# Second-query attention scaling and residual add moved from the Vector engine to ScalarE and GpSimd for the chunks before the last

A Trainium2 kernel in raw Bass, reviewed for correctness before it was run.

## The reference

~~~python
import numpy as np
import jax
import jax.numpy as jnp
def _softmax(x, axis=-1):
    return jax.nn.softmax(x, axis=axis)
def _gelu(x):
    return jax.nn.gelu(x, approximate=True)
def _silu(x):
    return jax.nn.silu(x)
def _sigmoid(x):
    return jax.nn.sigmoid(x)
def _layernorm(x, axis=-1, eps=1e-05):
    m = jnp.mean(x, axis=axis, keepdims=True)
    v = jnp.var(x, axis=axis, keepdims=True)
    return (x - m) / jnp.sqrt(v + eps)
def _scatter_add(tgt, idx, src, axis=0):
    return tgt.at[idx].add(src)
def _segment_sum(src, seg, n):
    return jax.ops.segment_sum(src, seg, n)
kernel_name = 'mk_prb_d1_jaxref_r8_69f707'
def setup_inputs(seed: int=0):
    np.random.seed(seed)
    _w = jnp.asarray
    def _L0_attn_setup():
        import jax, jax.numpy as jnp
        import numpy as np
        B, S, D = (8, 256, 128)
        EPS = 1e-07
        def _loc_weights(steps):
            idx = jnp.arange(steps)
            location = jnp.abs(idx[None, :] - idx[:, None]).astype(jnp.float32)
            lw = 1.0 / (location + EPS) * (location != 0).astype(jnp.float32)
            return lw
        key = jax.random.key(seed)
        kx, kw = jax.random.split(key)
        x = jax.random.normal(kx, (B, S, D), dtype=jnp.float32)
        limit = float(np.sqrt(6.0 / (D + D)))
        W = jax.random.uniform(kw, (D, D), dtype=jnp.float32, minval=-limit, maxval=limit)
        b = jnp.zeros((D,), dtype=jnp.float32)
        return {'x': x, 'W': W, 'b': b}
    _L0_attn_in = _L0_attn_setup()
    def _L0_ffn_setup():
        import jax, jax.numpy as jnp
        import numpy as np
        BS, SLEN, DIM = (1, 256, 128)
        NUM_EXPERTS, TOP_K = (8, 2)
        HID = 176
        def _masked_grouped_mm(x, w, onehot):
            g = jnp.einsum('tk,gnk->tgn', x, w, preferred_element_type=jnp.float32)
            return jnp.einsum('tgn,tg->tn', g, onehot)
        def moe_forward(x, gate_w, expert_bias, w_up, w_down, shared_w_up, shared_w_down):
            bs, slen, dim = x.shape
            xf = x.reshape(-1, dim)
            scores = jax.nn.sigmoid((xf @ gate_w.T).astype(jnp.float32))
            biased = scores + expert_bias
            _, sel = jax.lax.top_k(biased, TOP_K)
            top_scores = jnp.take_along_axis(scores, sel, axis=-1)
            flat_sel = sel.reshape(-1)
            counts = jnp.bincount(flat_sel, length=NUM_EXPERTS)
            order = jnp.argsort(flat_sel, stable=True)
            scores_sorted = top_scores.reshape(-1)[order]
            token_ids = order // TOP_K
            routed_in = (xf[token_ids] * scores_sorted[:, None]).astype(x.dtype)
            seg = jnp.repeat(jnp.arange(NUM_EXPERTS), counts, total_repeat_length=flat_sel.shape[0])
            onehot = jax.nn.one_hot(seg, NUM_EXPERTS, dtype=jnp.float32)
            h = _masked_grouped_mm(routed_in.astype(jnp.bfloat16), w_up.astype(jnp.bfloat16), onehot)
            h = jnp.square(jax.nn.relu(h.astype(jnp.bfloat16)))
            routed_out = _masked_grouped_mm(h.astype(jnp.bfloat16), w_down.astype(jnp.bfloat16), onehot)
            routed_out = routed_out.astype(jnp.bfloat16).astype(x.dtype)
            hs = jnp.square(jax.nn.relu(xf @ shared_w_up.T))
            shared_out = hs @ shared_w_down.T
            combined = jnp.zeros((flat_sel.shape[0], dim), routed_out.dtype).at[order].set(routed_out)
            out = combined.reshape(-1, TOP_K, dim).sum(axis=1) + shared_out
            return out.reshape(bs, slen, dim)
        key = jax.random.key(seed)
        k = jax.random.split(key, 6)
        s = 0.02
        return {'x': jax.random.normal(k[0], (BS, SLEN, DIM), jnp.float32), 'gate_w': jax.random.normal(k[1], (NUM_EXPERTS, DIM), jnp.float32) * s, 'expert_bias': jnp.zeros((NUM_EXPERTS,), jnp.float32), 'w_up': jax.random.normal(k[2], (NUM_EXPERTS, HID, DIM), jnp.float32) * s, 'w_down': jax.random.normal(k[3], (NUM_EXPERTS, DIM, HID), jnp.float32) * s, 'shared_w_up': jax.random.normal(k[4], (HID, DIM), jnp.float32) * s, 'shared_w_down': jax.random.normal(k[5], (DIM, HID), jnp.float32) * s}
    _L0_ffn_in = _L0_ffn_setup()
    _d = {'L0_attn_x': _L0_attn_in['x'], 'L0_attn_W': _L0_attn_in['W'], 'L0_attn_b': _L0_attn_in['b'], 'L0_ffn_gate_w': _L0_ffn_in['gate_w'], 'L0_ffn_expert_bias': _L0_ffn_in['expert_bias'], 'L0_ffn_w_up': _L0_ffn_in['w_up'], 'L0_ffn_w_down': _L0_ffn_in['w_down'], 'L0_ffn_shared_w_up': _L0_ffn_in['shared_w_up'], 'L0_ffn_shared_w_down': _L0_ffn_in['shared_w_down']}
    _x0 = _d['L0_attn_x']
    _d['L0_attn_x'] = jax.random.normal(jax.random.fold_in(jax.random.key(seed), 1), (16, 256, 128), dtype=_x0.dtype)
    del _x0
    return _d
def reference(L0_attn_x, L0_attn_W, L0_attn_b, L0_ffn_gate_w, L0_ffn_expert_bias, L0_ffn_w_up, L0_ffn_w_down, L0_ffn_shared_w_up, L0_ffn_shared_w_down):
    def _L0_attn_ref(x, W, b):
        import jax, jax.numpy as jnp
        import numpy as np
        B, S, D = (8, 256, 128)
        EPS = 1e-07
        def _loc_weights(steps):
            idx = jnp.arange(steps)
            location = jnp.abs(idx[None, :] - idx[:, None]).astype(jnp.float32)
            lw = 1.0 / (location + EPS) * (location != 0).astype(jnp.float32)
            return lw
        steps = x.shape[1]
        x_tran = jnp.matmul(x, W) + b
        weights = jnp.einsum('bsd,btd->bst', x_tran, x)
        lw = _loc_weights(steps)
        weights = jnp.exp(jnp.tanh(weights * lw))
        off_diag = 1.0 - jnp.eye(steps, dtype=weights.dtype)
        weights = weights * off_diag
        weights = weights / (jnp.sum(weights, axis=-1, keepdims=True) + EPS)
        return jnp.matmul(weights, x)
    def _L0_ffn_ref(x, gate_w, expert_bias, w_up, w_down, shared_w_up, shared_w_down):
        import jax, jax.numpy as jnp
        import numpy as np
        BS, SLEN, DIM = (1, 256, 128)
        NUM_EXPERTS, TOP_K = (8, 2)
        HID = 176
        def _masked_grouped_mm(x, w, onehot):
            g = jnp.einsum('tk,gnk->tgn', x, w, preferred_element_type=jnp.float32)
            return jnp.einsum('tgn,tg->tn', g, onehot)
        def moe_forward(x, gate_w, expert_bias, w_up, w_down, shared_w_up, shared_w_down):
            bs, slen, dim = x.shape
            xf = x.reshape(-1, dim)
            scores = jax.nn.sigmoid((xf @ gate_w.T).astype(jnp.float32))
            biased = scores + expert_bias
            _, sel = jax.lax.top_k(biased, TOP_K)
            top_scores = jnp.take_along_axis(scores, sel, axis=-1)
            flat_sel = sel.reshape(-1)
            counts = jnp.bincount(flat_sel, length=NUM_EXPERTS)
            order = jnp.argsort(flat_sel, stable=True)
            scores_sorted = top_scores.reshape(-1)[order]
            token_ids = order // TOP_K
            routed_in = (xf[token_ids] * scores_sorted[:, None]).astype(x.dtype)
            seg = jnp.repeat(jnp.arange(NUM_EXPERTS), counts, total_repeat_length=flat_sel.shape[0])
            onehot = jax.nn.one_hot(seg, NUM_EXPERTS, dtype=jnp.float32)
            h = _masked_grouped_mm(routed_in.astype(jnp.bfloat16), w_up.astype(jnp.bfloat16), onehot)
            h = jnp.square(jax.nn.relu(h.astype(jnp.bfloat16)))
            routed_out = _masked_grouped_mm(h.astype(jnp.bfloat16), w_down.astype(jnp.bfloat16), onehot)
            routed_out = routed_out.astype(jnp.bfloat16).astype(x.dtype)
            hs = jnp.square(jax.nn.relu(xf @ shared_w_up.T))
            shared_out = hs @ shared_w_down.T
            combined = jnp.zeros((flat_sel.shape[0], dim), routed_out.dtype).at[order].set(routed_out)
            out = combined.reshape(-1, TOP_K, dim).sum(axis=1) + shared_out
            return out.reshape(bs, slen, dim)
        return moe_forward(x, gate_w, expert_bias, w_up, w_down, shared_w_up, shared_w_down)
    x = L0_attn_x
    xn = _layernorm(x, axis=-1)
    x = x + _L0_attn_ref(xn, L0_attn_W, L0_attn_b) + _L0_ffn_ref(xn, L0_ffn_gate_w, L0_ffn_expert_bias, L0_ffn_w_up, L0_ffn_w_down, L0_ffn_shared_w_up, L0_ffn_shared_w_down)
    return x
_drawn_inputs = setup_inputs
def setup_inputs(seed=0):
    import zlib
    import numpy as np
    out = dict(_drawn_inputs(seed))
    spreads = {'L0_attn_b': (0.0, 0.8), 'L0_ffn_expert_bias': (0.0, 0.8)}
    factors = {'L0_ffn_gate_w': 8.0,
     'L0_ffn_w_up': 8.0,
     'L0_ffn_w_down': 8.0,
     'L0_ffn_shared_w_up': 3.717,
     'L0_ffn_shared_w_down': 3.457}
    for name, (base, spread) in spreads.items():
        noise = np.random.default_rng([zlib.crc32(name.encode()), seed]).standard_normal(out[name].shape)
        drawn = base * np.exp(spread * noise) if base else spread * noise
        out[name] = jnp.asarray(drawn.astype(out[name].dtype))
    for name, factor in factors.items():
        out[name] = (out[name] * factor).astype(out[name].dtype)
    return out
~~~

## The kernel before

This version passed the check below.

Parts that the change does not touch are left out, as marked.

~~~python
from contextlib import ExitStack
import concourse.bass as bass
from concourse import mybir
ALU = mybir.AluOpType
ACT = mybir.ActivationFunctionType
F32 = mybir.dt.float32
BF16 = mybir.dt.bfloat16
U16 = mybir.dt.uint16
I32 = mybir.dt.int32
U32 = mybir.dt.uint32
P = 128
D = 128
S = 256
E = 8
HID = 176
TAIL = HID - P
NH = E * HID
KT = NH // P
Q = 2
TILES = 4
CH = TILES * P
LN_EPS = 1e-5
ATT_EPS = 1e-7
W_AT, REST_AT, B_AT, EB_AT, EARLY = 0, D, D + 64, D + 65, D + 65 + E
SUP_AT, SDOWN_AT, STAIL_AT, LATE = 0, P, P + D, P + D + D
def moe_attention_kernel(nc, x, early, late, up, down, out):
    NCH = x.shape[0]
    with ExitStack() as ctx:
        def sb(name, shape, dt=F32):
            return ctx.enter_context(nc.sbuf_tensor(name, shape, dt))
        def ps(name, shape, dt=F32):
            return ctx.enter_context(nc.psum_tensor(name, shape, dt))
        def sem(name):
            return ctx.enter_context(nc.semaphore(name))
# ... lines 35 to 49 left out
        inv_dist = sb("inv_dist", [P, 2 * P])
        decay = sb("decay", [P, 4 * P])
        minus_half = sb("minus_half", [P, TILES])
        eps = sb("eps", [P, 1])
        std = sb("std", [P, TILES])
        unused = sb("unused", [P, 2])
        x_sb = sb("x_sb", [P, NCH, TILES, D])
        stats = sb("stats", [P, 2, TILES, 6])
        meanvar = sb("meanvar", [P, 2, TILES, 2])
        var_eps = sb("var_eps", [P, TILES])
        neg_mean = sb("neg_mean", [P, 2, TILES])
        rstd = sb("rstd", [P, 2, TILES])
        xn = sb("xn", [P, NCH, TILES, D + 2])
        xnT = sb("xnT", [P, 4, CH])
        xnTb = sb("xnTb", [P, 4, CH], BF16)
        planes = sb("planes", [P, 2, 2, TILES, D], U16)
        planesT = sb("planesT", [P, 2, 2, CH], U16)
        projT = sb("projT", [P, 2, CH])
        weighted = sb("weighted", [P, 2, Q, 2 * S])
        probs = sb("probs", [P, 2, Q, 2 * S])
        rowsum = sb("rowsum", [P, Q, 2])
        rownorm = sb("rownorm", [P, Q, 2])
        scaled = sb("scaled", [P, 2, 2, D])
        resid = sb("resid", [P, 2, TILES, D])
        final = sb("final", [P, NCH, TILES, D])
        gate_sign = sb("gate_sign", [P, 1])
        expneg = sb("expneg", [P, S])
        onep = sb("onep", [P, TILES, E])
        scores = sb("scores", [P, TILES, E])
        biased = sb("biased", [P, TILES, 2 * E])
        top8 = sb("top8", [P, TILES, E])
        pair = sb("pair", [P, TILES, E])
        marked = sb("marked", [P, TILES, 2 * E])
        hot = sb("hot", [P, TILES, E])
        gates = sb("gates", [P, 2, TILES, E])
        gated = sb("gated", [P, TILES, NH], BF16)
        hidden = sb("hidden", [P, TILES, NH], BF16)
        hiddenT = sb("hiddenT", [P, 2, TILES, KT, P], BF16)
        srelu = sb("srelu", [P, 2, CH])
        shidden = sb("shidden", [P, 2, CH])
        rest_relu = sb("rest_relu", [P, 2, S])
        rest_hidden = sb("rest_hidden", [P, 4, S])
        h_ps = ps("h_ps", [P, 3 * CH])
        dots_ps = ps("dots", [P, CH])
        small = ps("small", [P, CH])
        side = ps("side", [P, CH])
        out_ps = ps("out_ps", [P, 2 * CH])
# ... lines 97 to 120 left out
        tanh_done, exp_done, masked = sem("tanh_done"), sem("exp_done"), sem("masked")
        attn_made, attn_step, attn_taken = sem("attn_made"), sem("attn_step"), sem("attn_taken")
        attn_scaled, first_resid = sem("attn_scaled"), sem("first_resid")
        pool_squared = sem("pool_squared")
        second_scaled, second_resid = sem("second_scaled"), sem("second_resid")
        topk_step, gates_ready = sem("topk_step"), sem("gates_ready")
        h_made, h_taken, squared = sem("h_made"), sem("h_taken"), sem("squared")
# ... lines 128 to 134 left out
        sup_made, sup_taken, sup_squared = sem("sup_made"), sem("sup_taken"), sem("sup_squared")
        out_made, sdown_made, final_ready, stored = sem("out_made"), sem("sdown_made"), sem("final_ready"), sem("stored")
        WARM = 10
        HALF = NH // 2
        PARTS = ((0, 4), (4, 8), (8, KT))
        K = 2
        LOGITS = 64 + E
        BY_DMA = (2, 4, 5, 6, 7)
        MARK = 2.0 ** 127
        def wait(engine, s, value):
            if value > 0:
                engine.wait_ge(s, value)
        def exp_bank(c):
            return small[:, S:2 * S] if c else out_ps[:, CH:CH + S]
        def proj_bank(c):
            return small if c > 1 else side
        def attend_bank(c, q):
            return out_ps[:, CH:2 * CH] if c == 0 and q == 1 else side[:, :]
        LAST = NCH - 1
# ... lines 154 to 192 left out
        def _(sp):
            def load_x(c):
                sp.dma_start(x_sb[:, c, :, :].rearrange("p t d -> p (t d)"), x[c, :, :]).then_inc(x_loaded[c], 16)
            def turn(c, t):
                if c == 0 and t == TILES - 1:
# ... lines 198 to 200 left out
                if c == LAST and t == TILES - 2:
                    sp.wait_ge(third_half_squared, 1)
                wait(sp, out_made, TILES * (c - 2) + t + 1)
                sp.dma_start_transpose(hiddenT[:, c % 2, t, :, :], hidden[:, t, :]).then_inc(hT_loaded[c % 2][t], 16)
            def turn_planes(c):
                sp.wait_ge(planes_split, merges(c))
                wait(sp, xT_merged, merges(c) - 2)
                sp.dma_start_transpose(
                    planesT[:, plane_slot(c), :, :].rearrange("p h (t n) -> p (h t) n", n=P),
                    planes[:, plane_slot(c), :, :, :].rearrange("p h t d -> p (h t d)")
                ).then_inc(planes_turned[plane_slot(c)], 16)
            def store_last(h):
                sp.wait_ge(final_ready, 2 * LAST + h + 1)
                sp.dma_start(out[LAST, :, 2 * h * D:(2 * h + 2) * D],
                             final[:, LAST, 2 * h:2 * h + 2, :].rearrange("p t d -> p (t d)")).then_inc(stored, 16)
            def store_tile(t):
                sp.wait_ge(final_ready, 2 * LAST + TILES - t + 1)
                sp.dma_start(out[LAST, :, t * D:(t + 1) * D], final[:, LAST, t, :]).then_inc(stored, 16)
            def store(c):
                sp.wait_ge(final_ready, 2 * (c + 1))
                sp.dma_start(out[c, :, :], final[:, c, :, :].rearrange("p t d -> p (t d)")).then_inc(stored, 16)
            sp.dma_start(x_sb[:, 0, 0:2, :].rearrange("p t d -> p (t d)"), x[0, :, 0:2 * D]).then_inc(x_first[0], 16)
            load_x(1)
            load_x(2)
# ... lines 225 to 245 left out
        def _(pool):
# ... lines 247 to 253 left out
            def rsqrt(c):
                wait(pool, rstd_ready, c - 1)
                pool.wait_ge(stats_ready, c + 1)
                g.tensor_scalar(var_eps[:, :], meanvar[:, c % 2, :, 1], LN_EPS, 1.0, ALU.add, ALU.mult
                                ).then_inc(rstd_step, 1)
                g.tensor_scalar(neg_mean[:, c % 2, :], meanvar[:, c % 2, :, 0], -1.0, 0.0, ALU.mult, ALU.add
                                ).then_inc(rstd_step, 1)
                pool.wait_ge(rstd_step, 2 * c)
# ... lines 262 to 268 left out
            def normalize(c, at=0, to=TILES):
                pool.wait_ge(rstd_ready, c)
                for t in range(at, to):
                    g.tensor_scalar(xn[:, c, t, 0:D], x_sb[:, c, t, :], neg_mean[:, c % 2, t:t + 1],
                                    rstd[:, c % 2, t:t + 1], ALU.add, ALU.mult).then_inc(xn_ready, 1)
            def normalize_fourth():
                t = TILES - 1
                pool.wait_ge(first_rstd, 1)
                g.tensor_scalar(xn[:, 0, t, 0:D], x_sb[:, 0, t, :], meanvar[:, 0, t, 0:1],
                                rstd[:, 0, t:t + 1], ALU.subtract, ALU.mult).then_inc(fourth_xn_ready, 1)
            def make_gates(c):
                pool.wait_ge(marks_set, c + 1)
                g.tensor_scalar(hot[:, :, :], marked[:, :, 0:E], MARK, None, ALU.is_equal).then_inc(hot_step, 1)
                pool.wait_ge(hot_step, c)
                wait(pool, h_taken, TILES * (c - 1))
                g.tensor_tensor(gates[:, c % 2, :, :], hot[:, :, :], scores[:, :, :], ALU.mult).then_inc(gates_ready, 1)
            def finish_decay():
# ... lines 286 to 290 left out
            def split(c):
                pool.wait_ge(xn_ready, xns(c, TILES - 1))
                wait(pool, planes_turned[plane_slot(c)], planes_count(c) - 16)
                g.tensor_copy(planes[:, plane_slot(c), :, :, :],
                              xn[:, c, :, 0:D].bitcast(U16).rearrange("p t (d h) -> p h t d", h=2)
                              ).then_inc(planes_split, 1)
            def merge(c):
                pool.wait_ge(planes_turned[plane_slot(c)], planes_count(c))
                wait(pool, sup_made, c - 3)
                wait(pool, dots_made, Q * (c - 3))
                wait(pool, xTb_ready, c - 3)
                g.tensor_copy(xnT[:, c % 4, :].bitcast(U16).rearrange("p (n h) -> p h n", h=2),
                              planesT[:, plane_slot(c), :, :]).then_inc(xT_merged, 1)
            def narrow(c):
                if c not in BY_DMA:
                    pool.wait_ge(xT_taken, taken(c))
                else:
                    pool.wait_ge(xT_merged, merges(c))
                if c == 0:
                    pool.wait_ge(first_half_taken, 1)
                wait(pool, h_made, TILES * (c - 3))
                g.tensor_copy(xnTb[:, c % 4, :], xnT[:, c % 4, :]).then_inc(xTb_ready, 1)
            def mask(c, q):
                pool.wait_ge(exp_done, Q * c + q + 1)
                own = probs[:, c % 2, q, :].rearrange("p (n s) -> p n s", s=P)[:, 0:4:3, :]
                g.affine_select(out=own, in_=own, compare_op=ALU.not_equal, fill=0.0, base=0,
                                pattern=[[0, 2], [-1, P]], channel_multiplier=1).then_inc(masked, 1)
            def square_shared(c):
                pool.wait_ge(sup_taken, c + 1)
                wait(pool, sdown_made, c - 1)
                g.tensor_tensor(shidden[:, c % 2, :], srelu[:, c % 2, :], srelu[:, c % 2, :], ALU.mult
                                ).then_inc(sup_squared, 1)
            def add_x(c):
                pool.wait_ge(attn_scaled, c + 1)
                wait(pool, final_ready, 2 * (c - 1))
                g.tensor_tensor(resid[:, c % 2, 0:2, :], scaled[:, c % 2, :, :], x_sb[:, c, 0:2, :], ALU.add
                                ).then_inc(first_resid, 1)
            def add_second_x():
                pool.wait_ge(second_scaled, 1)
                g.tensor_tensor(resid[:, 0, 2:4, :], scaled[:, 1, :, :], x_sb[:, 0, 2:4, :], ALU.add
                                ).then_inc(second_resid, 1)
            def square_rest(c):
                pool.wait_ge(rest_taken, c + 1)
                wait(pool, sdown_made, c - 3)
                g.tensor_tensor(rest_hidden[:, c % 4, :], rest_relu[:, c % 2, :], rest_relu[:, c % 2, :], ALU.mult
                                ).then_inc(rest_squared, 1)
            def square_first_chunk_end():
                pool.wait_ge(h_taken, TILES)
                g.tensor_tensor(hidden[:, TILES - 1, :], gated[:, TILES - 1, :], gated[:, TILES - 1, :], ALU.mult
                                ).then_inc(pool_squared, 1)
            def narrow_ident():
                pool.wait_ge(ident_made, 1)
                g.tensor_copy(ident_b[:, :], ident[:, :]).then_inc(ident_narrowed, 1)
            g.memset(xn[:, :, :, D:D + 2], 1.0).then_inc(ones_set, 1)
            g.dma_start(upT[:, :], up).then_inc(up_cast, 16)
            finish_decay()
            g.dma_start(downT[:, :, :].rearrange("p k d -> p (k d)"), down).then_inc(down_cast, 16)
            normalize_fourth()
            narrow(0)
            rsqrt(1)
            normalize(1, 0, 2)
            rsqrt(2)
            normalize(2, 0, 3)
            narrow(1)
            normalize(2, 3, 4)
            split(2)
            mask(0, 0)
            mask(0, 1)
            square_rest(0)
            merge(2)
            square_shared(0)
            mask(1, 0)
            make_gates(1)
            square_first_chunk_end()
            add_second_x()
            mask(1, 1)
            rsqrt(3)
            add_x(0)
            normalize(3)
            narrow(2)
            square_rest(1)
            mask(2, 0)
            make_gates(2)
            square_rest(2)
            narrow_ident()
            add_x(1)
            square_shared(1)
            mask(2, 1)
            narrow(3)
            for k in range(3, NCH + 1):
                f, c = k, k - 1
                if k + 1 < NCH:
                    rsqrt(k + 1)
                    normalize(k + 1)
                    split(k + 1)
                add_x(c)
                if f < NCH:
                    square_rest(f)
                if f < NCH:
                    make_gates(f)
                square_shared(c)
                if f < NCH:
                    mask(f, 0)
                if k + 1 < NCH:
                    merge(k + 1)
                if f < NCH:
                    mask(f, 1)
                if k + 1 < NCH:
                    narrow(k + 1)
        @block.scalar
        def _(act):
            a = nc.scalar
            act.dma_start(x_sb[:, 0, 2:4, :].rearrange("p t d -> p (t d)"), x[0, :, 2 * D:4 * D]).then_inc(x_first[1], 16)
            act.dma_start(early_sb[:, :], early).then_inc(early_loaded, 16)
            def root():
                act.wait_ge(eps_set, 1)
                a.activation(unused[:, 0:1], eps[:, :], ACT.Sqrt)
                act.wait_ge(stats_ready, 1)
                a.activation(std[:, :], meanvar[:, 0, :, 1], ACT.Sqrt, bias=eps[:, :]).then_inc(std_made, 1)
                a.activation(unused[:, 1:2], eps[:, :], ACT.Exp)
            def take_xT(c):
                act.wait_ge(xT_made, taken(c))
                wait(act, sup_made, c - 3)
                wait(act, dots_made, Q * (c - 3))
                wait(act, xTb_ready, c - 3)
                if c == 0:
                    a.activation(xnT[:, 0, S:CH], dots_ps[:, 0:S], ACT.Copy).then_inc(xT_taken, 1)
# ... lines 418 to 422 left out
            def exp_logits(c):
                act.wait_ge(rest_made, c + 1)
                if c == 0:
                    act.wait_ge(sign_set, 2)
                wait(act, expT_made, c)
                a.activation(expneg[:, :], small[:, 0:S], ACT.Exp, scale=gate_sign[:, :]).then_inc(logits_taken, 1)
            def relu_rest(c):
                act.wait_ge(rest_made, c + 1)
                wait(act, rest_squared, c - 1)
                a.activation(rest_relu[:, c % 2, :], small[:, 0:S], ACT.Relu).then_inc(rest_taken, 1)
            def take_pair(c):
                act.wait_ge(top_found, c + 1)
                if c == 0:
                    act.wait_ge(fillers_set, 2)
                wait(act, marks_set, c)
                a.activation(pair[:, :, 0:2], top8[:, :, 0:2], ACT.Copy).then_inc(pair_set, 1)
            def take_first_proj(half):
                act.wait_ge(early_loaded, 16)
                act.wait_ge(proj_made if half else first_proj_made, 1)
                cols = slice(half * S, (half + 1) * S)
                a.activation(projT[:, 0, cols], side[:, cols], ACT.Identity, bias=b_sb
                             ).then_inc(proj_taken if half else first_proj_taken, 1)
            def take_proj(c):
                act.wait_ge(proj_made, c + 1)
                wait(act, dots_made, Q * (c - 1))
                a.activation(projT[:, c % 2, :], proj_bank(c)[:, :], ACT.Identity, bias=b_sb).then_inc(proj_taken, 1)
            def take_tanh(c, q):
                act.wait_ge(dots_taken, Q * c + q + 1)
                a.activation(weighted[:, c % 2, q, :], weighted[:, c % 2, q, :], ACT.Tanh).then_inc(tanh_done, 1)
            def take_exp(c, q):
                act.wait_ge(tanh_done, Q * c + q + 1)
                wait(act, attn_made, Q * (c - 2) + q + 1)
                a.activation(probs[:, c % 2, q, :], weighted[:, c % 2, q, :], ACT.Exp).then_inc(exp_done, 1)
            def relu_shared(c):
                act.wait_ge(sup_made, c + 1)
                wait(act, sup_squared, c - 1)
                a.activation(srelu[:, c % 2, :], shared_bank(c), ACT.Relu).then_inc(sup_taken, 1)
            def scale_attention(c):
                act.wait_ge(attn_step, 2 * Q * c + 2)
                if c == 1:
                    act.wait_ge(second_resid, 1)
                wait(act, first_resid, c - 1)
                for t in range(2):
                    last = a.activation(scaled[:, c % 2, t, :], side[:, t * (D + 1):t * (D + 1) + D], ACT.Identity,
                                        scale=rownorm[:, 0, t:t + 1])
                last.then_inc(attn_scaled, 1)
            def scale_second():
                act.wait_ge(attn_step, 4)
                for t in range(2):
                    last = a.activation(scaled[:, 1, t, :], attend_bank(0, 1)[:, t * (D + 1):t * (D + 1) + D],
                                        ACT.Identity, scale=rownorm[:, 1, t:t + 1])
                last.then_inc(second_scaled, 1)
            def square_third():
                t = TILES - 2
                act.wait_ge(hT_loaded[(LAST - 1) % 2][t], hT_count(LAST - 1))
                act.wait_ge(half_taken, t + 1)
                a.activation(hidden[:, t, 0:HALF], gated[:, t, 0:HALF], ACT.Square).then_inc(third_half_squared, 1)
                act.wait_ge(h_taken, TILES * LAST + t + 1)
                a.activation(hidden[:, t, HALF:NH], gated[:, t, HALF:NH], ACT.Square).then_inc(squared, 1)
            def square_last():
                t = TILES - 1
                act.wait_ge(hT_loaded[(LAST - 1) % 2][t], hT_count(LAST - 1))
                act.wait_ge(half_taken, TILES)
                a.activation(hidden[:, t, 0:HALF], gated[:, t, 0:HALF], ACT.Square).then_inc(half_squared, 1)
                act.wait_ge(h_taken, TILES * NCH)
                a.activation(hidden[:, t, HALF:NH], gated[:, t, HALF:NH], ACT.Square).then_inc(squared, 1)
            def take_turned(part):
                at, to = PARTS[part]
                act.wait_ge(turned, part + 1)
                act.wait_ge(out_made, TILES * (LAST - 1))
                a.activation(hiddenT[:, LAST % 2, TILES - 1, at:to, :].rearrange("p j n -> p (j n)"),
                             turn_at(part)[:, 0:(to - at) * P], ACT.Copy).then_inc(turned_taken[part], 1)
            def square(c, t):
# ... lines 496 to 500 left out
            take_xT(0)
            copy_decay()
            take_first_proj(0)
            exp_logits(0)
            relu_rest(0)
            take_first_proj(1)
            take_pair(0)
            take_xT(1)
            take_tanh(0, 0)
            take_exp(0, 0)
            relu_rest(1)
            exp_logits(1)
            take_proj(1)
            take_tanh(0, 1)
            square(0, 0)
            take_exp(0, 1)
            take_tanh(1, 0)
            square(0, 1)
            relu_shared(0)
            take_pair(1)
            take_exp(1, 0)
            scale_attention(0)
            square(0, 2)
            scale_second()
            relu_rest(2)
            exp_logits(2)
            take_tanh(1, 1)
            take_exp(1, 1)
            scale_attention(1)
            square(1, 0)
            take_proj(2)
            square(1, 1)
            take_pair(2)
            take_tanh(2, 0)
            take_exp(2, 0)
            square(1, 2)
            relu_shared(1)
            take_xT(3)
            take_tanh(2, 1)
            square(1, 3)
            take_exp(2, 1)
            for k in range(3, NCH):
                f, c = k, k - 1
                exp_logits(f)
                relu_rest(f)
                scale_attention(c)
                square(c, 0)
                square(c, 1)
                take_proj(f)
                take_pair(f)
                relu_shared(c)
                square(c, 2)
                take_tanh(f, 0)
                take_exp(f, 0)
                square(c, 3)
                take_tanh(f, 1)
                take_exp(f, 1)
            square(LAST, 0)
            scale_attention(LAST)
            relu_shared(LAST)
            square(LAST, 1)
            square_third()
            square_last()
            take_turned(0)
            take_turned(2)
        @block.vector
        def _(dve):
            v = nc.vector
            def set_constants():
                v.memset(eps[:, :], LN_EPS).then_inc(eps_set, 1)
                v.memset(gate_sign[:, :], 0.0).then_inc(sign_step, 1)
                v.memset(biased[:, :, E:2 * E], -MARK).then_inc(fillers_set, 1)
# ... lines 573 to 576 left out
            def decay_distance():
# ... lines 578 to 580 left out
                dve.wait_ge(decay_step, 1)
                v.tensor_scalar(inv_dist[:, :], dist[:, :], ATT_EPS, None, ALU.add).then_inc(decay_step, 1)
                dve.wait_ge(decay_step, 2)
            def decay_inverse(at, to):
                v.reciprocal(decay[:, at:to], inv_dist[:, at:to]).then_inc(inverse_made, 1)
            def norm_stats(c):
# ... lines 587 to 589 left out
                for t in order:
                    if c == 0 and t % 2 == 0:
                        dve.wait_ge(x_first[t // 2], 16)
                    v.bn_stats(stats[:, c % 2, t, :], x_sb[:, c, t, :]).then_inc(stats_step, 1)
                dve.wait_ge(stats_step, TILES * (c + 1))
                if c == 2:
# ... lines 596 to 602 left out
            def normalize_first():
# ... lines 604 to 606 left out
                for t in range(TILES - 1):
                    v.tensor_scalar(xn[:, 0, t, 0:D], x_sb[:, 0, t, :], meanvar[:, 0, t, 0:1],
                                    rstd[:, 0, t:t + 1], ALU.subtract, ALU.mult).then_inc(first_xn_ready, 1)
            def normalize_second(t):
                dve.wait_ge(rstd_ready, 1)
                v.tensor_scalar(xn[:, 1, t, 0:D], x_sb[:, 1, t, :], meanvar[:, 1, t, 0:1],
                                rstd[:, 1, t:t + 1], ALU.subtract, ALU.mult).then_inc(second_xn_ready, 1)
            def take_first_half():
# ... lines 615 to 618 left out
            def route_one(c):
                dve.wait_ge(expT_made, c + 1)
                v.tensor_scalar(onep[:, :, :].rearrange("p (h i) e -> p i h e", h=2),
                                exp_bank(c).rearrange("p (i h n) -> p i h n", i=2, h=2)[:, :, :, 0:E],
                                1.0, None, ALU.add).then_inc(expT_taken, 1)
            def route_scores(c):
                dve.wait_ge(expT_taken, c + 1)
                wait(dve, gates_ready, c)
                if c == 0:
                    dve.wait_ge(decay_copied, 1)
                v.reciprocal(scores_at(c), onep[:, :, :]).then_inc(topk_step, 1)
            def route_bias(c):
# ... lines 631 to 634 left out
                if c == 0:
                    dve.wait_ge(fillers_set, 2)
                v.tensor_tensor(biased[:, :, 0:E], scores_at(c), bias, ALU.add).then_inc(topk_step, 1)
            def route_top(c):
                then(c, 2)
                wait(dve, pair_set, c)
                for t in range(TILES):
                    last = v.max(top8[:, t, :], biased[:, t, 0:E])
                last.then_inc(top_found, 1)
            def route_mark(c):
                dve.wait_ge(pair_set, c + 1)
                wait(dve, hot_step, c - 1)
                for t in range(TILES):
                    last = v.match_replace(marked[:, t, 0:E + 6], pair[:, t, :], biased[:, t, 0:E + 6], MARK)
# ... lines 649 to 653 left out
            def weigh(c, q):
# ... lines 655 to 657 left out
                dve.wait_ge(dots_made, Q * c + q + 1)
                wait(dve, exp_done, Q * (c - 2) + q + 1)
                v.tensor_tensor(weighted[:, c % 2, q, :], dots_bank(c, q), decay[:, :], ALU.mult
                                ).then_inc(dots_taken, 1)
# ... lines 662 to 676 left out
                    if half == 0:
                        dve.wait_ge(half_made, t + 1)
                        dve.wait_ge(gates_ready, NCH)
                    else:
                        dve.wait_ge(h_made, TILES * LAST + t + 1)
                    cols = slice(half * HALF, (half + 1) * HALF)
                    share = gates[:, LAST % 2, t, half * E // 2:(half + 1) * E // 2].rearrange(
                        "p (e a) -> p e a", a=1).to_broadcast([P, E // 2, HID])
                    v.scalar_tensor_tensor(out=gated[:, t, cols].rearrange("p (e h) -> p e h", e=E // 2),
                                           in0=h_ps[:, cols].rearrange("p (e h) -> p e h", e=E // 2), scalar=0.0,
                                           in1=share, op0=ALU.max, op1=ALU.mult
                                           ).then_inc(h_taken if half else half_taken, 1)
            def attend_sums(c, q):
                dve.wait_ge(attn_made, Q * c + q + 1)
                if q == 0:
                    wait(dve, attn_scaled, c)
                sums = attend_bank(c, q)[:, 0:2 * (D + 1)].rearrange("p (t n) -> p t n", t=2)[:, :, D]
                v.tensor_scalar(rowsum[:, q, :], sums, ATT_EPS, None, ALU.add).then_inc(attn_step, 1)
            def attend_norm(c, q):
                dve.wait_ge(attn_step, 2 * (Q * c + q) + 1)
                v.reciprocal(rownorm[:, q, :], rowsum[:, q, :]).then_inc(attn_step, 1)
            def attend(c):
                dve.wait_ge(attn_step, 2 * (Q * c + 1) + 2)
                for t in range(2):
                    last = v.scalar_tensor_tensor(
                        out=resid[:, c % 2, 2 + t, :], in0=attend_bank(c, 1)[:, t * (D + 1):t * (D + 1) + D],
                        scalar=rownorm[:, 1, t:t + 1], in1=x_sb[:, c, 2 + t, :],
                        op0=ALU.mult, op1=ALU.add)
                last.then_inc(attn_taken, 1)
            def finish(c, h):
                if h == 0:
                    if c == LAST:
                        dve.wait_ge(out_made, TILES * LAST + 2)
                    else:
                        dve.wait_ge(sdown_made, c + 1)
                    dve.wait_ge(first_resid, c + 1)
                else:
                    dve.wait_ge(out_made, TILES * (c + 1))
                    if c == 0:
                        dve.wait_ge(second_resid, 1)
                    else:
                        dve.wait_ge(attn_taken, c)
                v.tensor_tensor(final[:, c, 2 * h:2 * h + 2, :], out_bank(c, h).rearrange("p (t d) -> p t d", t=2),
                                resid[:, c % 2, 2 * h:2 * h + 2, :], ALU.add).then_inc(final_ready, 1)
            def finish_tile(t):
                dve.wait_ge(out_made, TILES * LAST + (TILES if t == 2 else TILES - 1))
                dve.wait_ge(attn_taken, LAST)
                v.tensor_tensor(final[:, LAST, t, :], out_at(LAST, t), resid[:, LAST % 2, t, :], ALU.add
                                ).then_inc(final_ready, 1)
            set_constants()
            decay_distance()
# ... lines 728 to 751 left out
            route_bias(1)
            attend_sums(0, 0)
            route_top(1)
            attend_norm(0, 0)
            gate(0, 3)
            attend_sums(0, 1)
            route_mark(1)
            weigh(1, 1)
            attend_norm(0, 1)
            gate(1, 0)
            attend_sums(1, 0)
            attend_norm(1, 0)
            norm_stats(3)
            route_one(2)
            gate(1, 1)
            route_scores(2)
            route_bias(2)
            attend_sums(1, 1)
            route_top(2)
            gate(1, 2)
            weigh(2, 0)
            attend_norm(1, 1)
            route_mark(2)
            attend(1)
            finish(0, 0)
            gate(1, 3)
            finish(0, 1)
            weigh(2, 1)
            for k in range(3, NCH):
                f, c, o, g = k, k - 1, k - 2, k + 1
                gate(c, 0)
                attend_sums(c, 0)
                attend_norm(c, 0)
                if g < NCH:
                    norm_stats(g)
                gate(c, 1)
                route_one(f)
                route_scores(f)
                attend_sums(c, 1)
                route_bias(f)
                attend_norm(c, 1)
                attend(c)
                finish(o, 0)
                route_top(f)
                gate(c, 2)
                weigh(f, 0)
                route_mark(f)
                gate(c, 3)
                finish(o, 1)
                weigh(f, 1)
            gate_halves(0)
            attend_sums(LAST, 0)
            attend_norm(LAST, 0)
            gate_halves(1)
            finish(LAST - 1, 0)
            gate_halves(2)
            finish(LAST - 1, 1)
            gate_halves(3)
            at, to = PARTS[1]
            dve.wait_ge(turned, 2)
            dve.wait_ge(out_made, TILES * (LAST - 1))
            v.tensor_copy(hiddenT[:, LAST % 2, TILES - 1, at:to, :].rearrange("p j n -> p (j n)"),
                          turn_at(1)[:, 0:(to - at) * P]).then_inc(turned_taken[1], 1)
            attend_sums(LAST, 1)
            attend_norm(LAST, 1)
            finish(LAST, 0)
            attend(LAST)
            finish_tile(3)
            finish_tile(2)
        @block.tensor
        def _(pe):
# ... lines 823 to 885 left out
            def dots(c, q):
# ... lines 887 to 900 left out
                last.then_inc(dots_made, 1)
            def attend(c, q):
                pe.wait_ge(masked, Q * c + q + 1)
                if c == 0 and q == 0:
                    pe.wait_ge(ones_set, 1)
                if q == 0:
                    if c == 0:
                        pe.wait_ge(proj_taken, 2)
                    elif c == 1:
                        pe.wait_ge(attn_scaled, 1)
                    else:
                        pe.wait_ge(sup_taken, c)
                elif c == 0:
                    pe.wait_ge(dots_taken, 2)
                else:
                    pe.wait_ge(attn_scaled, c + 1)
                for t in range(2):
                    for k in range(2):
                        last = t_.matmul(attend_bank(c, q)[:, t * (D + 1):(t + 1) * (D + 1)],
                                         probs[:, c % 2, q, k * S + t * P:k * S + (t + 1) * P],
                                         xn[:, c, 2 * q + k, 0:D + 1], start=(k == 0), stop=(k == 1))
                last.then_inc(attn_made, 1)
            def shared_main(c):
                if c == 0:
                    pe.wait_ge(late_loaded, 16)
                    pe.wait_ge(gates_ready, 1)
                if c == LAST:
                    pe.wait_ge(proj_taken, c + 1)
                elif c > 0:
                    pe.wait_ge(attn_taken, c)
                t_.matmul(shared_bank(c), supT, xnT[:, c % 4, :], start=True, stop=True).then_inc(sup_made, 1)
            def up_tile(c, t):
                if c == 0 and t == 0:
                    pe.wait_ge(up_cast, 16)
                if t == 0:
                    pe.wait_ge(xTb_ready, c + 1)
                wait(pe, h_taken, TILES * c + t)
                for at in range(0, NH, CH):
                    to = min(at + CH, NH)
                    last = t_.matmul(h_ps[:, at:to], xnTb[:, c % 4, t * P:(t + 1) * P], upT[:, at:to],
                                     start=True, stop=True)
                last.then_inc(h_made, 1)
            def up_by_bank(t):
                if t == 0:
                    pe.wait_ge(xTb_ready, NCH)
                for bank, at in enumerate(range(0, NH, CH)):
                    to = min(at + CH, NH)
                    if bank == 0 and t > 0:
                        pe.wait_ge(half_taken, t)
                    if bank == 1 or t == 0:
                        pe.wait_ge(h_taken, TILES * LAST + t)
                    made = t_.matmul(h_ps[:, at:to], xnTb[:, LAST % 4, t * P:(t + 1) * P], upT[:, at:to],
                                     start=True, stop=True)
# ... lines 954 to 957 left out
            def shared_down_rest(c):
# ... lines 959 to 961 left out
                if c == 0:
                    pe.wait_ge(second_scaled, 1)
                else:
                    pe.wait_ge(final_ready, 2 * (c - 1) if pair_second(c) else 2 * c)
                for i in range(2):
                    for h in range(2):
# ... lines 968 to 973 left out
            def shared_down_main(c):
                pe.wait_ge(sup_squared, c + 1)
                if pair_second(c):
                    pe.wait_ge(final_ready, 2 * c)
                for t in range(TILES):
                    last = t_.matmul(out_at(c, t), shidden[:, c % 2, t * P:(t + 1) * P], sdown_main,
                                     start=False, stop=(t < 2 and c < LAST), skip_group_check=True)
                last.then_inc(sdown_made, 1)
            def down_tile(c, t):
# ... lines 983 to 985 left out
                if t == 0:
                    wait(pe, final_ready, 2 * c - 1)
                pe.wait_ge(hT_loaded[c % 2][t], hT_count(c))
                for j in range(KT):
# ... lines 990 to 1034 left out
            up_tile(0, 2)
            attend(0, 0)
            dots(1, 1)
            up_tile(0, 3)
            attend(0, 1)
            rest(2)
            up_tile(1, 0)
            down_tile(0, 0)
            attend(1, 0)
            down_tile(0, 1)
            shared_down_rest(0)
# ... lines 1046 to 1048 left out
            project(2)
            attend(1, 1)
            up_tile(1, 2)
            dots(2, 0)
# ... lines 1053 to 1060 left out
            for k in range(3, NCH):
                f, c, o = k, k - 1, k - 2
                up_tile(c, 0)
                attend(c, 0)
                if pair_second(o):
                    shared_down_main(o)
# ... lines 1067 to 1075 left out
                transpose_exp(f)
                attend(c, 1)
                project(f)
                up_tile(c, 2)
# ... lines 1080 to 1087 left out
            up_by_bank(0)
            attend(c, 0)
            shared_main(c)
            up_by_bank(1)
# ... lines 1092 to 1097 left out
            up_by_bank(3)
            attend(c, 1)
            shared_down_main(c)
            down_tile(c, 0)
# ... lines 1102 to 1105 left out
def kernel(**inputs):
# ... lines 1107 to 1113 left out
    NB = x.shape[0]
    NCH = NB // Q
# ... lines 1116 to 1133 left out
    for name, a in (("x", x_in), ("early", early), ("late", late), ("up", up), ("down", down)):
        a = _np.ascontiguousarray(a)
        arrays[f"in_{name}"] = a
        args.append(nc.dram_tensor(f"in_{name}", a.shape, _mybir.dt.from_np(a.dtype), kind="ExternalInput").ap())
    args.append(nc.dram_tensor("out_y", (NCH, P, TILES * D), _mybir.dt.float32, kind="ExternalOutput").ap())
# ... lines 1139 to 1143 left out
~~~

## The change

The Vector engine used to normalise the second sequence's attention output and add the input in one step, `attend(c)`, for every chunk after the first. The change extends the chunk-0 path to every chunk but the last. ScalarE scales the PSUM result by `rownorm` into a new double-buffered `scaled_second`, and GpSimd adds `x_sb` into `resid`. This takes two PSUM-reading instructions per chunk off the Vector queue, and `shared_main` now releases the `side` bank on `second_scaled`. The last chunk keeps the fused Vector form for a short tail.

~~~diff
--- before.py
+++ after.py
@@ -69,8 +69,9 @@
         probs = sb("probs", [P, 2, Q, 2 * S])
         rowsum = sb("rowsum", [P, Q, 2])
         rownorm = sb("rownorm", [P, Q, 2])
         scaled = sb("scaled", [P, 2, 2, D])
+        scaled_second = sb("scaled_second", [P, 2, 2, D])
         resid = sb("resid", [P, 2, TILES, D])
         final = sb("final", [P, NCH, TILES, D])
         gate_sign = sb("gate_sign", [P, 1])
         expneg = sb("expneg", [P, S])
@@ -324,11 +325,12 @@
                 pool.wait_ge(attn_scaled, c + 1)
                 wait(pool, final_ready, 2 * (c - 1))
                 g.tensor_tensor(resid[:, c % 2, 0:2, :], scaled[:, c % 2, :, :], x_sb[:, c, 0:2, :], ALU.add
                                 ).then_inc(first_resid, 1)
-            def add_second_x():
-                pool.wait_ge(second_scaled, 1)
-                g.tensor_tensor(resid[:, 0, 2:4, :], scaled[:, 1, :, :], x_sb[:, 0, 2:4, :], ALU.add
+            def add_second_x(c):
+                pool.wait_ge(second_scaled, c + 1)
+                wait(pool, final_ready, 2 * (c - 1))
+                g.tensor_tensor(resid[:, c % 2, 2:4, :], scaled_second[:, c % 2, :, :], x_sb[:, c, 2:4, :], ALU.add
                                 ).then_inc(second_resid, 1)
             def square_rest(c):
                 pool.wait_ge(rest_taken, c + 1)
                 wait(pool, sdown_made, c - 3)
@@ -361,9 +363,9 @@
             square_shared(0)
             mask(1, 0)
             make_gates(1)
             square_first_chunk_end()
-            add_second_x()
+            add_second_x(0)
             mask(1, 1)
             rsqrt(3)
             add_x(0)
             normalize(3)
@@ -373,8 +375,9 @@
             make_gates(2)
             square_rest(2)
             narrow_ident()
             add_x(1)
+            add_second_x(1)
             square_shared(1)
             mask(2, 1)
             narrow(3)
             for k in range(3, NCH + 1):
@@ -387,8 +390,10 @@
                 if f < NCH:
                     square_rest(f)
                 if f < NCH:
                     make_gates(f)
+                if c < LAST:
+                    add_second_x(c)
                 square_shared(c)
                 if f < NCH:
                     mask(f, 0)
                 if k + 1 < NCH:
@@ -458,19 +463,19 @@
                 wait(act, sup_squared, c - 1)
                 a.activation(srelu[:, c % 2, :], shared_bank(c), ACT.Relu).then_inc(sup_taken, 1)
             def scale_attention(c):
                 act.wait_ge(attn_step, 2 * Q * c + 2)
-                if c == 1:
-                    act.wait_ge(second_resid, 1)
                 wait(act, first_resid, c - 1)
                 for t in range(2):
                     last = a.activation(scaled[:, c % 2, t, :], side[:, t * (D + 1):t * (D + 1) + D], ACT.Identity,
                                         scale=rownorm[:, 0, t:t + 1])
                 last.then_inc(attn_scaled, 1)
-            def scale_second():
-                act.wait_ge(attn_step, 4)
+            def scale_second(c):
+                act.wait_ge(attn_step, 2 * (Q * c + 1) + 2)
+                wait(act, second_resid, c - 1)
                 for t in range(2):
-                    last = a.activation(scaled[:, 1, t, :], attend_bank(0, 1)[:, t * (D + 1):t * (D + 1) + D],
+                    last = a.activation(scaled_second[:, c % 2, t, :],
+                                        attend_bank(c, 1)[:, t * (D + 1):t * (D + 1) + D],
                                         ACT.Identity, scale=rownorm[:, 1, t:t + 1])
                 last.then_inc(second_scaled, 1)
             def square_third():
                 t = TILES - 2
@@ -520,17 +525,18 @@
             take_pair(1)
             take_exp(1, 0)
             scale_attention(0)
             square(0, 2)
-            scale_second()
+            scale_second(0)
             relu_rest(2)
             exp_logits(2)
             take_tanh(1, 1)
             take_exp(1, 1)
             scale_attention(1)
             square(1, 0)
             take_proj(2)
             square(1, 1)
+            scale_second(1)
             take_pair(2)
             take_tanh(2, 0)
             take_exp(2, 0)
             square(1, 2)
@@ -545,8 +551,9 @@
                 relu_rest(f)
                 scale_attention(c)
                 square(c, 0)
                 square(c, 1)
+                scale_second(c)
                 take_proj(f)
                 take_pair(f)
                 relu_shared(c)
                 square(c, 2)
@@ -696,8 +703,9 @@
                 dve.wait_ge(attn_step, 2 * (Q * c + q) + 1)
                 v.reciprocal(rownorm[:, q, :], rowsum[:, q, :]).then_inc(attn_step, 1)
             def attend(c):
                 dve.wait_ge(attn_step, 2 * (Q * c + 1) + 2)
+                dve.wait_ge(final_ready, 2 * (c - 1))
                 for t in range(2):
                     last = v.scalar_tensor_tensor(
                         out=resid[:, c % 2, 2 + t, :], in0=attend_bank(c, 1)[:, t * (D + 1):t * (D + 1) + D],
                         scalar=rownorm[:, 1, t:t + 1], in1=x_sb[:, c, 2 + t, :],
@@ -771,9 +779,8 @@
             gate(1, 2)
             weigh(2, 0)
             attend_norm(1, 1)
             route_mark(2)
-            attend(1)
             finish(0, 0)
             gate(1, 3)
             finish(0, 1)
             weigh(2, 1)
@@ -789,9 +796,8 @@
                 route_scores(f)
                 attend_sums(c, 1)
                 route_bias(f)
                 attend_norm(c, 1)
-                attend(c)
                 finish(o, 0)
                 route_top(f)
                 gate(c, 2)
                 weigh(f, 0)
@@ -926,9 +932,9 @@
                     pe.wait_ge(gates_ready, 1)
                 if c == LAST:
                     pe.wait_ge(proj_taken, c + 1)
                 elif c > 0:
-                    pe.wait_ge(attn_taken, c)
+                    pe.wait_ge(second_scaled, c + 1)
                 t_.matmul(shared_bank(c), supT, xnT[:, c % 4, :], start=True, stop=True).then_inc(sup_made, 1)
             def up_tile(c, t):
                 if c == 0 and t == 0:
                     pe.wait_ge(up_cast, 16)
~~~

## The check

The check is the build for the chip, then a run in the instruction-level simulator with its race detector on. The run must end, and the outputs must be finite and agree with the reference within bounds. The ways it can end:

A. it passes
B. a data race: two accesses to the same memory (SBUF, PSUM or DRAM) that nothing orders, a PSUM bank conflict among them
C. a semaphore race: a wait that different increments can meet, or an increment or clear that is not ordered with a wait and can change what the wait sees
D. deadlock or hang: instructions wait on each other for ever, whether the build finds the cycle, the simulator stops, or the run times out
E. NaN or inf turns up in an output or on the way
F. wrong values: finite, but they differ from the reference by more than the check allows
G. a read of memory that was never written or still holds another tile's data, or an access out of bounds
H. the build refuses the kernel: no space, an operand or instruction that the hardware rules do not allow, or a check of the builder such as low-precision accumulation
I. the chip stops the program with an error

## The review, before the run

The input has 16 sequences and `Q = 2`, so `NCH = NB // Q` is 8 and `LAST` is 7.

**Semaphore counts, the riskiest area.** The change moves the producer of `resid[:, c % 2, 2:4, :]` for chunks 1 to 6. Three semaphores matter.

- `second_scaled`: `scale_second` runs for c = 0, 1 and 2..6, one increment each. The waits `second_scaled, c + 1` in `add_second_x(c)` and `shared_main(c)` match. `shared_main(LAST)` takes its other branch.
- `second_resid`: `add_second_x` runs for c = 0, 1 and 2..6 (`if c < LAST`). `wait(act, second_resid, c - 1)` protects the `scaled_second` slot of chunk c-2. This is safe.
- `attn_taken`: the only visible increment is `last.then_inc(attn_taken, 1)` in the Vector `attend(c)`. Before, it ran for c = 1..7, giving 7 increments. The diff deletes `attend(1)` and the loop's `attend(c)`, so only `attend(LAST)` remains and the total is 1.

The consumers of `attn_taken` on the Vector engine are unchanged. No hunk touches `finish`, which still reads:

`if c == 0: dve.wait_ge(second_resid, 1)` / `else: dve.wait_ge(attn_taken, c)`

Trace the Vector queue. `finish(0, 0)` and `finish(0, 1)` pass, because chunk 0 uses `second_resid`. In the first loop trip k = 3, so o = 1, and `finish(1, 0)` passes on `first_resid`. Then `finish(1, 1)` waits for `attn_taken >= 1`. The sole producer, `attend(LAST)`, sits after the loop in the same in-order queue, so the Vector engine blocks on its own later instruction.

`final_ready` stops at 3. `store(1)` needs 4, and later PE and GpSimd waits on `final_ready` starve too. The later waits are also too high: `finish(2, 1)` needs 2, and `finish_tile` has `dve.wait_ge(attn_taken, LAST)`, which needs 7 of a possible 1.

`finish(c, 1)` should wait for `second_resid >= c + 1` when c < LAST, and `finish_tile` for `attn_taken >= 1`. A left-out increment of `attn_taken` is implausible: the old count of 7 from `attend` equals the `LAST` that `finish_tile` waits for.

**Could anything fail before that point?**

- `side` bank: ScalarE reads it after `attn_step >= 2 * (Q * c + 1) + 2`, which follows the Vector reads by `attend_sums(c, 1)`. `shared_main(c)` waits for `second_scaled`, and PE `attend(c + 1, 0)` waits for `sup_taken`. Ordered.
- `rownorm[:, 1]` and `rowsum[:, 1]`: for chunks 1 to 6, their rewrite for c+1 lies behind PE `attend(c + 1, 0)`, which lies behind `shared_main(c)` and so behind `scale_second(c)`. Ordered.
- `resid` upper half: `add_second_x(c)` waits for `final_ready, 2 * (c - 1)`, which covers `finish(c - 2, 1)`. For c = 2 it needs 2, which is reached.
- `scaled[:, 1]`: the dropped wait in `scale_attention(1)` guarded a shared slot that `scaled_second` has now replaced. Safe.
- Earlier cycles: `scale_second(1)` needs `attend_norm(1, 1)`. Of ScalarE's work, everything ahead of that on Vector needs only what ScalarE issues earlier, such as `take_proj(2)` and `square` work. `route_mark(2)`, which needs `take_pair(2)`, comes after it. No cycle.
- Space and operands: `scaled_second` adds 2 KiB per partition. The GpSimd add touches only SBUF, as the Trainium skill's PSUM page requires, and ScalarE does the PSUM read.
- Numerics: same products and sums, split over two fp32 instructions.

A small doubt remains over a left-out PE writer of `side` that relied on Vector program order. `proj_bank` for c > 1 is `small`, and the visible users of `side` are covered.

The least trustworthy place is `dve.wait_ge(attn_taken, c)` in `finish`.

A 2%, B 3%, C 1%, D 92%, E 0.5%, F 0.5%, G 0.5%, H 0.5%, I 0%.
Forecast: D

## The result

The version deadlocked.

~~~text
DeadlockException: Deadlock detected!
simulate(): machine quiescent with 24 timeline(s) still parked — deadlock:
  core 0 I-1103: parked on SemWait { wait: SyncWait { sync_type: semaphore, id: 165, ant_name: Some("attn_taken"), wait_mode: sem_ge_imm, wait_value: Some(1), wait_reg: None }, receive_overhead_ns: 7 }
  core 0 I-1105: parked on DeviceAcquire { device: Engine { engine: DVE, component: WAIT_STAGE }, role: OTHER, parts: DeviceParts { mask: 65535, mode: 0 } }
  core 0 I-1776: parked on DeviceAcquire { device: Engine { engine: PE, component: WAIT_STAGE }, role: OTHER, parts: DeviceParts { mask: 65535, mode: 0 } }
  core 0 I-1776: parked on SemWait { wait: SyncWait { sync_type: semaphore, id: 201, ant_name: Some("final_ready"), wait_mode: sem_ge_imm, wait_value: Some(4), wait_reg: None }, receive_overhead_ns: 29 }
  core 0 I-1777: parked on DeviceAcquire { device: Engine { engine: PE, component: WAIT_STAGE }, role: OTHER, parts: DeviceParts { mask: 65535, mode: 0 } }
  core 0 I-1778: parked on DeviceAcquire { device: Engine { engine: PE, component: WAIT_STAGE }, role: OTHER, parts: DeviceParts { mask: 65535, mode: 0 } }
  core 0 I-1779: parked on DeviceAcquire { device: Engine { engine: PE, component: WAIT_STAGE }, role: OTHER, parts: DeviceParts { mask: 65535, mode: 0 } }
  core 0 I-1781: parked on DeviceAcquire { device: Engine { engine: PE, component: WAIT_STAGE }, role: OTHER, parts: DeviceParts { mask: 65535, mode: 0 } }
  core 0 I-325: parked on SemWait { wait: SyncWait { sync_type: semaphore, id: 161, ant_name: Some("exp_done"), wait_mode: sem_ge_imm, wait_value: Some(8), wait_reg: None }, receive_overhead_ns: 35 }
  core 0 I-327: parked on DeviceAcquire { device: Engine { engine: Pool, component: WAIT_STAGE }, role: OTHER, parts: DeviceParts { mask: 65535, mode: 0 } }
  core 0 I-639: parked on SemWait { wait: SyncWait { sync_type: semaphore, id: 159, ant_name: Some("dots_taken"), wait_mode: sem_ge_imm, wait_value: Some(8), wait_reg: None }, receive_overhead_ns: 8 }
  core 0 I-641: parked on DeviceAcquire { device: Engine { engine: Activation, component: WAIT_STAGE }, role: OTHER, parts: DeviceParts { mask: 65535, mode: 0 } }
  core 0 I-93: parked on SemWait { wait: SyncWait { sync_type: semaphore, id: 201, ant_name: Some("final_ready"), wait_mode: sem_ge_imm, wait_value: Some(4), wait_reg: None }, receive_overhead_ns: 0 }
  Core 0: DVE waits for an instruction of its own.
[cut]
~~~

## The repair

A later version passed the same check. Against the failing version:

~~~diff
--- before.py
+++ after.py
@@ -714,27 +714,24 @@
             def finish(c, h):
                 if h == 0:
                     if c == LAST:
                         dve.wait_ge(out_made, TILES * LAST + 2)
                     else:
                         dve.wait_ge(sdown_made, c + 1)
                     dve.wait_ge(first_resid, c + 1)
                 else:
                     dve.wait_ge(out_made, TILES * (c + 1))
-                    if c == 0:
-                        dve.wait_ge(second_resid, 1)
-                    else:
-                        dve.wait_ge(attn_taken, c)
+                    dve.wait_ge(second_resid, c + 1)
                 v.tensor_tensor(final[:, c, 2 * h:2 * h + 2, :], out_bank(c, h).rearrange("p (t d) -> p t d", t=2),
                                 resid[:, c % 2, 2 * h:2 * h + 2, :], ALU.add).then_inc(final_ready, 1)
             def finish_tile(t):
                 dve.wait_ge(out_made, TILES * LAST + (TILES if t == 2 else TILES - 1))
-                dve.wait_ge(attn_taken, LAST)
+                dve.wait_ge(attn_taken, 1)
                 v.tensor_tensor(final[:, LAST, t, :], out_at(LAST, t), resid[:, LAST % 2, t, :], ALU.add
                                 ).then_inc(final_ready, 1)
             set_constants()
             decay_distance()
             decay_inverse(0, P)
             decay_inverse(P, P + P // 2)
             norm_stats(0)
             decay_inverse(P + P // 2, 2 * P)
             normalize_first()
~~~

## Which parts matter

Each of these was run through the same check:

- only the part of the repair at lines 723 to 726 (from `if c == 0:`) of the failing version: deadlocked, as before
- only the part of the repair at lines 731 to 731 (from `dve.wait_ge(attn_taken, LAST)`) of the failing version: deadlocked, as before

## Why

The fault is a semaphore whose producer moved while its waiters stayed. The change deletes the Vector calls `attend(1)` and, in the loop, `attend(c)`. It replaces them for chunks 1 to 6 with `scale_second(c)` on ScalarE and `add_second_x(c)` on GpSimd, which increments `second_resid`.

The only printed increment of `attn_taken` is `last.then_inc(attn_taken, 1)` in the Vector `attend`. After the change only `attend(LAST)` is called, so `attn_taken` can reach 1 and no more.

`finish` was left as `if c == 0: dve.wait_ge(second_resid, 1)`, `else: dve.wait_ge(attn_taken, c)`. `finish(0, 1)` passes on `second_resid`. In the loop trip k = 3, o is 1, so that trip calls `finish(1, 0)`, which passes, and later `finish(1, 1)`. The latter waits for `attn_taken` to reach 1.

In code order the waiter stands inside the loop, and the holder `attend(LAST)` stands after the loop, further down the same Vector queue. The Vector engine therefore waits for an instruction that it will issue only later. That is the parked `attn_taken` wait with value 1 and the line `Core 0: DVE waits for an instruction of its own.`

The other parked waits follow by count.

- **`final_ready`**: it has `finish(0, 0)`, `finish(0, 1)` and `finish(1, 0)`, so it stays at 3, and two waits for 4 are parked. `store(1)` waits for 2 * (1 + 1) = 4. A PE instruction waits for 4 too.
- **`dots_taken` 8**: this is the wait of `take_tanh(3, 1)`. Its producer `weigh(3, 1)` comes directly after `finish(1, 1)` in trip k = 3.
- **`exp_done` 8**: this is the wait of `mask(3, 1)` on GpSimd, fed by `take_exp(3, 1)`, which ScalarE issues after `take_tanh(3, 1)`.

In the GpSimd code `mask(3, 1)` comes after `add_second_x(1)` and `add_second_x(2)`. So the GpSimd engine had already passed the add that fills chunk 1's upper half of `resid`. The Vector engine was waiting on the wrong semaphore, not for missing work.

The repair has two parts, and the runs show that neither is enough alone.

- **`finish`** now has `dve.wait_ge(second_resid, c + 1)`. `add_second_x` increments once for each of chunks 0 to 6, seven in all, and `finish(c, 1)` runs for the same chunks with thresholds 1 to 7. With only this part the run still deadlocked. By the code, `finish_tile(3)` still asks `dve.wait_ge(attn_taken, LAST)`, which is 7 with eight chunks, against one increment.
- **`finish_tile`** now has `dve.wait_ge(attn_taken, 1)`, the whole count that `attend(LAST)` supplies. With only this part `finish(1, 1)` blocks as before, and that run deadlocked too.

Together they cure the fault. Each wait now names the semaphore of the instruction that really writes the `resid` slice being read. Deleting the waits instead would have left `finish` without a direct wait on the GpSimd add that writes its input (not run).

`scaled_second`, the new waits in `add_second_x` and `scale_second`, the `second_scaled` wait in `shared_main` and the added `final_ready` wait in `attend` have nothing to do with the hang. The repair leaves them all as they are.

Two things stay open. The PE wait could belong to `shared_down_rest` or `shared_down_main`, since the definition of `pair_second` is left out. The messages of the two partial runs are not printed, so the place where each stopped is reasoned from the code.

## On a chip

It would hang on a chip too: the Trainium skill's PSUM page says that VectorE's queue is strict FIFO, and its page on debugging hangs lists unsatisfiable semaphore waits as a cause of hangs. The Vector engine would stop at `finish(1, 1)` and the execute would end in a timeout; no chip run is shown.

## The review in hindsight

The review was right, and the deciding step was to count increments of a semaphore that the change takes a producer away from: "only `attend(LAST)` remains and the total is 1". It then read the untouched `finish` against that count and placed waiter and producer in one queue. The parked `attn_taken` wait with value 1 is the one it named. It also gave both halves of the repair, and the partial runs show that both are needed.

It rightly closed the risk of a hidden increment by noting that the old total of 7 equals the `LAST` in `finish_tile`.

One detail was loose: "later PE and GpSimd waits on `final_ready` starve too". GpSimd's first `final_ready` wait for 4 is in `add_x(3)`, in trip k = 4. The log shows it stopped earlier, on `exp_done`, because the Vector engine never reached `weigh(3, 1)` and ScalarE stalled on `dots_taken`. The review did not follow that chain, but the forecast did not depend on it.

## What to carry to other kernels

When a change moves a step to another engine, list every semaphore that the old step incremented, count the increments that are left, and compare that count with every wait on the semaphore, including waits in functions that the change does not touch. A threshold written as a chunk index, such as `c` or `LAST`, assumes an increment per chunk and must be recounted, or moved to the new producer's semaphore, when the producer runs fewer times. A wait in a loop for a value of one or more, on a semaphore that starts at zero and whose only remaining producer stands after that loop in the same engine's queue, can never be met. Here correcting one of two stale waits still deadlocked, so search for all of them before running again.
